# A change to a kernel

A Trainium2 kernel in Tile. Each change is traced through the code before it is run; then its result is given, and at the end why.

## The reference

~~~python
import numpy as np
import jax
import jax.numpy as jnp
def _softmax(x, axis=-1):
    return jax.nn.softmax(x, axis=axis)
def _gelu(x):
    return jax.nn.gelu(x, approximate=True)
def _silu(x):
    return jax.nn.silu(x)
def _sigmoid(x):
    return jax.nn.sigmoid(x)
def _layernorm(x, axis=-1, eps=1e-05):
    m = jnp.mean(x, axis=axis, keepdims=True)
    v = jnp.var(x, axis=axis, keepdims=True)
    return (x - m) / jnp.sqrt(v + eps)
def _scatter_add(tgt, idx, src, axis=0):
    return tgt.at[idx].add(src)
def _segment_sum(src, seg, n):
    return jax.ops.segment_sum(src, seg, n)
kernel_name = 'mk_gnn_preln_d2_gnn_r8_89a80f'
def setup_inputs(seed: int=0):
    np.random.seed(seed)
    _w = jnp.asarray
    def _rec_inputs():
        import jax
        import jax.numpy as jnp
        _gk = jax.random.key(seed)
        x = -0.0005121 + 1.001 * jax.random.normal(jax.random.fold_in(_gk, 1), (6250, 64), jnp.float32)
        _s = jax.random.randint(jax.random.fold_in(_gk, 2), (100000,), 0, 6250, jnp.int32)
        _d = jax.random.randint(jax.random.fold_in(_gk, 3), (100000,), 0, 6250, jnp.int32)
        _loop = jnp.arange(6250, dtype=jnp.int32)
        src = jnp.concatenate([_s, _d, _loop])
        dst = jnp.concatenate([_d, _s, _loop])
        _o = jnp.argsort(dst, stable=True)
        src = src[_o]
        dst = dst[_o]
        edge_attr_64 = 0.000189758 + 1.00013 * jax.random.normal(jax.random.fold_in(_gk, 11), (206250, 64), jnp.float32)
        edge_weight = jax.random.uniform(jax.random.fold_in(_gk, 13), (206250,), jnp.float32, 0.0, 0.999998)
        return (x, src, dst, edge_attr_64, edge_weight)
    x, src, dst, edge_attr_64, edge_weight = _rec_inputs()
    def _L0_gnn_setup():
        import jax, jax.numpy as jnp
        import numpy as np
        N, E = (6250, 100000)
        NODE_D, EDGE_D, HID = (64, 64, 64)
        key = jax.random.key(seed)
        ks = jax.random.split(key, 12)
        node_features = jax.random.normal(ks[0], (N, NODE_D), dtype=jnp.float32)
        edge_index = jax.random.randint(ks[1], (2, E), 0, N, dtype=jnp.int64)
        edge_features = jax.random.normal(ks[2], (E, EDGE_D), dtype=jnp.float32)
        s = 0.05
        W1 = jax.random.normal(ks[3], (NODE_D + EDGE_D, HID), dtype=jnp.float32) * s
        b1 = jax.random.normal(ks[4], (HID,), dtype=jnp.float32) * s
        W2 = jax.random.normal(ks[5], (HID, HID), dtype=jnp.float32) * s
        b2 = jax.random.normal(ks[6], (HID,), dtype=jnp.float32) * s
        U1 = jax.random.normal(ks[7], (NODE_D + HID, HID), dtype=jnp.float32) * s
        c1 = jax.random.normal(ks[8], (HID,), dtype=jnp.float32) * s
        U2 = jax.random.normal(ks[9], (HID, NODE_D), dtype=jnp.float32) * s
        c2 = jax.random.normal(ks[10], (NODE_D,), dtype=jnp.float32) * s
        return {'node_features': node_features, 'edge_index': edge_index, 'edge_features': edge_features, 'W1': W1, 'b1': b1, 'W2': W2, 'b2': b2, 'U1': U1, 'c1': c1, 'U2': U2, 'c2': c2}
    _L0_gnn_all = _L0_gnn_setup()
    _L0_gnn_in = {k: v for k, v in _L0_gnn_all.items() if k in ('W1', 'b1', 'W2', 'b2', 'U1', 'c1', 'U2', 'c2')}
    del _L0_gnn_all
    def _L1_gnn_setup():
        import jax, jax.numpy as jnp
        import numpy as np
        N_NODES = 6250
        N_EDGES = 100000
        D_FEAT = 64
        key = jax.random.key(seed)
        k1, k2, k3 = jax.random.split(key, 3)
        x = jax.random.normal(k1, (N_NODES, D_FEAT), dtype=jnp.float32)
        eidx = jax.random.randint(k2, (2, N_EDGES), 0, N_NODES, dtype=jnp.int64)
        enorm = jax.random.uniform(k3, (N_EDGES,), dtype=jnp.float32)
        return {'x': x, 'eidx': eidx, 'enorm': enorm}
    _L1_gnn_all = _L1_gnn_setup()
    _L1_gnn_in = {k: v for k, v in _L1_gnn_all.items() if k in ()}
    del _L1_gnn_all
    return {'x': x, 'src': src, 'dst': dst, 'edge_attr_64': edge_attr_64, 'edge_weight': edge_weight, 'L0_gnn_W1': _L0_gnn_in['W1'], 'L0_gnn_b1': _L0_gnn_in['b1'], 'L0_gnn_W2': _L0_gnn_in['W2'], 'L0_gnn_b2': _L0_gnn_in['b2'], 'L0_gnn_U1': _L0_gnn_in['U1'], 'L0_gnn_c1': _L0_gnn_in['c1'], 'L0_gnn_U2': _L0_gnn_in['U2'], 'L0_gnn_c2': _L0_gnn_in['c2']}
def reference(x, src, dst, edge_attr_64, edge_weight, L0_gnn_W1, L0_gnn_b1, L0_gnn_W2, L0_gnn_b2, L0_gnn_U1, L0_gnn_c1, L0_gnn_U2, L0_gnn_c2):
    import jax
    import jax.numpy as jnp
    def _L0_gnn_ref(node_features, edge_index, edge_features, W1, b1, W2, b2, U1, c1, U2, c2):
        import jax, jax.numpy as jnp
        import numpy as np
        N, E = (6250, 100000)
        NODE_D, EDGE_D, HID = (64, 64, 64)
        src = edge_index[0]
        dst = edge_index[1]
        src_features = node_features[src]
        msg_input = jnp.concatenate([src_features, edge_features], axis=-1)
        h = jax.nn.relu(msg_input @ W1 + b1)
        messages = h @ W2 + b2
        aggregated = jax.ops.segment_sum(messages, dst, num_segments=node_features.shape[0])
        update_input = jnp.concatenate([node_features, aggregated], axis=-1)
        g = jax.nn.relu(update_input @ U1 + c1)
        new_node_features = g @ U2 + c2
        return new_node_features
    def _L1_gnn_ref(x, eidx, enorm):
        import jax, jax.numpy as jnp
        import numpy as np
        N_NODES = 6250
        N_EDGES = 100000
        D_FEAT = 64
        sidx, tidx = (eidx[0], eidx[1])
        message = x[sidx] * enorm[:, None]
        res = jax.ops.segment_sum(message, tidx, num_segments=x.shape[0])
        return res
    edge_index = jnp.stack([src, dst])
    h = jnp.maximum(_layernorm(x, axis=-1), 0.0)
    x = x + _L0_gnn_ref(h, edge_index, edge_attr_64, L0_gnn_W1, L0_gnn_b1, L0_gnn_W2, L0_gnn_b2, L0_gnn_U1, L0_gnn_c1, L0_gnn_U2, L0_gnn_c2)
    h = jnp.maximum(_layernorm(x, axis=-1), 0.0)
    x = x + _L1_gnn_ref(h, edge_index, edge_weight)
    return x
_drawn_inputs = setup_inputs
def setup_inputs(seed=0):
    import zlib
    import numpy as np
    out = dict(_drawn_inputs(seed))
    spreads = {}
    factors = {'edge_attr_64': 3.034, 'L0_gnn_c1': 4.032, 'L0_gnn_b1': 2.75}
    for name, (base, spread) in spreads.items():
        noise = np.random.default_rng([zlib.crc32(name.encode()), seed]).standard_normal(out[name].shape)
        drawn = base * np.exp(spread * noise) if base else spread * noise
        out[name] = jnp.asarray(drawn.astype(out[name].dtype))
    for name, factor in factors.items():
        out[name] = (out[name] * factor).astype(out[name].dtype)
    return out
~~~

## The kernel

This version passes the check below. Parts that the changes do not touch are left out, as marked.

~~~python
from contextlib import ExitStack
import numpy as np
import concourse.bass as bass
from concourse import mybir
from concourse.masks import make_identity
from concourse._compat import with_exitstack
F32 = mybir.dt.float32
BF16 = mybir.dt.bfloat16
F16 = mybir.dt.float16
I16 = mybir.dt.int16
I32 = mybir.dt.int32
AF = mybir.ActivationFunctionType
ALU = mybir.AluOpType
AX = mybir.AxisListType
PSUM = bass.MemoryType.PSUM
DRAM = bass.MemoryType.DRAM
P = 128
D = 64
W = 64
CT = 16
HC = CT // 2
SC = 4 * CT
# ... lines 23 to 32 stand in the diff
CF = 2
TR = 11
GBUF = 5
FILL = 2
SLICE = 5
HP = 800
GB = (4, 4, 8, 8, 8, 8)
EQ = 231
A_END = 0.84
SINGLE = 3
QC = 4 * BC
UC = 64
# ... lines 45 to 47 left out
class Dims:
    def __init__(self, n, e):
        self.n, self.e = n, e
        self.nb = -(-n // P)
        self.np_ = self.nb * P
        self.t = -(-e // P)
        self.nch = -(-(self.t + 2) // CT)
# ... lines 55 to 110 left out
def gnn(ctx: ExitStack, tc, dm: Dims, a, out):
    nc = tc.nc
    NB, NPD, TP, NCH, NCK, NPR = dm.nb, dm.np_, dm.tp, dm.nch, dm.nchunk, dm.npair
    BANKS = dm.banks
    NPB = -(-NPR // P)
    NU = NPD // UC
    UPC = BC // UC
    cp = ctx.enter_context(tc.tile_pool(name="cp", bufs=1))
    dr = ctx.enter_context(tc.tile_pool(name="dr", bufs=1, space=DRAM))
    st = ctx.enter_context(tc.tile_pool(name="st", bufs=2))
    ident = cp.tile([P, P], F32, name="ident")
    make_identity(nc, ident)
    iot_i = cp.tile([P, P], I32, name="iot_i")
    nc.gpsimd.iota(iot_i, pattern=[[1, P]], base=0, channel_multiplier=0)
    pb98_i = cp.tile([P, NPB], I32, name="pb98_i")
    nc.gpsimd.iota(pb98_i, pattern=[[2 * NB * P, NPB]], base=0, channel_multiplier=2 * NB)
    cmp_i = cp.tile([P, NB], I32, name="cmp_i")
    nc.gpsimd.iota(cmp_i, pattern=[[P, NB]], base=0, channel_multiplier=1)
    iot = cp.tile([P, P], F32, name="iot")
    ident16 = cp.tile([P, P], F16, name="ident16")
    iot4 = cp.tile([P, P, 4], F16, name="iot4")
    iev4 = cp.tile([P, W // 2, 4], F16, name="iev4")
    ones = cp.tile([P, 1], F32, name="ones")
    nc.gpsimd.memset(ones, 1.0)
    ones16 = cp.tile([P, 1], F16, name="ones16")
    nc.gpsimd.memset(ones16, 1.0)
    pb98 = cp.tile([P, NPB], F32, name="pb98")
# ... lines 138 to 143 stand in the diff
    wb = cp.tile([D + 1, D], F32, name="wb")
# ... lines 145 to 158 stand in the diff
    etab = dr.tile([dm.ep, 3], F32, name="etab")
    JS = NB - SINGLE
    adr = [dr.tile([dm.cols(k) // UC, P, JS, UC], F32, name=f"adr{k}") for k in range(NCK)]
    asd = [dr.tile([P, SINGLE, min(QC, NPD - q)], F32, name=f"asd{q}") for q in range(0, NPD, QC)]
    def gather(to, table, idx):
        nc.gpsimd.indirect_dma_start(
            out=to, out_offset=None, in_=table, in_offset=bass.IndirectOffsetOnAxis(ap=idx, axis=0)
        )
    gp = ctx.enter_context(tc.tile_pool(name="gp", bufs=GBUF))
    ip = ctx.enter_context(tc.tile_pool(name="ip", bufs=2))
    srcs = {}
    def load_src(k):
        if k < dm.nsc:
            srcs[k] = ip.tile([P, SC], I32, tag="src", name="src")
            nc.scalar.dma_start(srcs[k], a["src_c"][k])
    def gathers(c):
        if c == 0:
            load_src(0)
# ... lines 177 to 185 stand in the diff
    for first, end, step in OFFS:
        for c in range(max(8, int(first * NCH)), int(end * NCH) - 1, step):
            lead[c] = min(step, c - offs[-1]) if offs else step
            offs.append(c)
    gs = {c: gathers(c) for c in range(raw)}
    def half(k):
        return slice((k % 2) * D, (k % 2) * D + D)
    def layer_norm(x, k, tag, pool, sq_tag):
        s = st.tile([P, k], F32, tag=f"{tag}s", name=f"{tag}s", bufs=3)
        nc.vector.tensor_reduce(s, x, axis=AX.X, op=ALU.add)
        nc.vector.tensor_scalar(s, s, -1.0 / D, None, op0=ALU.mult)
        nc.vector.tensor_tensor(x, x, s[:, :, None].to_broadcast([P, k, D]), op=ALU.add)
        yield
        sq = pool.tile([P, k, D], F32, tag=sq_tag, name="lnsq")
        nc.scalar.activation(sq, x, AF.Square)
        yield
        ve = st.tile([P, k], F32, tag=f"{tag}ve", name=f"{tag}ve")
        nc.vector.tensor_reduce(ve, sq, axis=AX.X, op=ALU.add)
        nc.vector.tensor_scalar(ve, ve, 1.0 / D, EPS, op0=ALU.mult, op1=ALU.add)
        yield
        sd = st.tile([P, k], F32, tag=f"{tag}sd", name=f"{tag}sd")
# ... lines 207 to 227 left out
    def rstd_end(mv, k, tag, ve, sd):
        r = root_end(k, tag, ve, sd)
        nm = st.tile([P, k], F32, tag=f"{tag}nm", name=f"{tag}nm")
        nc.vector.scalar_tensor_tensor(nm, mv[:, :, 0], -1.0, r, op0=ALU.mult, op1=ALU.mult)
        return r, nm
    def stats(mv, s, tag):
        bs = st.tile([P, 6], F32, tag=f"{tag}bs", name=f"{tag}bs", bufs=4)
        nc.vector.bn_stats(bs, s)
        nc.vector.bn_aggr(mv, bs)
    def update_loads(k, pool):
        b0, nb = BANKS[k]
        n0, nk = b0 * P, nb * P
        hb = pool.tile([D, BC], F32, tag="hb", name="hb", bufs=1)
        q0, q1 = b0 // 2 * P, -(-(b0 + nb) // 2) * P
        for r in range(2):
            if nb > 1 or b0 % 2 == r:
                nc.sync.dma_start(
                    hb[:, :nk].rearrange("d (q r n) -> d q r n", r=min(2, nb), n=P)[:, :, r if nb > 1 else 0, :],
                    htd[half(r), q0:q1].rearrange("d (q n) -> d q n", n=P),
                )
# ... lines 248 to 259 stand in the diff
            nc.tensor.matmul(
                pn[:, i * D : (i + 1) * D], gt[:, i * P : (i + 1) * P], u2c, start=True, stop=True
            )
        xs = xb[:, :nb, :]
        nc.vector.tensor_tensor(xs, pn[:, : nb * D].rearrange("p (b d) -> p b d", d=D), xs, op=ALU.add)
        mv = st.tile([P, nb, 2], F32, tag="umv", name="umv")
        for i in range(nb):
            stats(mv[:, i, :], xs[:, i, :], "u")
        rs = rstd_of(mv, nb, "u")
        r, nm = rs()
        for i in range(nb):
# ... lines 271 to 277 stand in the diff
        tc.tile_pool(name="pre", bufs=2) as pre,
        tc.tile_pool(name="prep", bufs=2, space=PSUM) as prep,
        tc.manual_schedule(engines={mybir.EngineType.DVE, mybir.EngineType.Activation, mybir.EngineType.PE}),
    ):
        x_nm = pre.tile([P, NB, D], F32, name="x_nm", bufs=1)
        groups = []
        for n in GB + (NB,):
            g0 = groups[-1][1] if groups else 0
            if g0 < NB:
                groups.append((g0, min(NB, g0 + n)))
        w1a, w1b = (cp.tile([P, P], F32, name=n) for n in ("w1a", "w1b"))
        for w in (w1a, w1b):
            nc.vector.memset(w, 0.0)
        warm = st.tile([P, 1], F32, tag="warm", name="warm", bufs=1)
        nc.scalar.activation(warm, ones, AF.Sqrt)
        def load_x(i):
            g0, g1 = groups[i]
            (nc.scalar if i % 2 else nc.sync).dma_start(x_nm[:, g0:g1, :], a["xb"][:, g0:g1, :])
        for i in range(len(groups)):
            load_x(i)
        for h in range(2):
# ... lines 299 to 304 stand in the diff
        nc.scalar.dma_start(wst, a["ws"].to_broadcast([P, TP]))
        for h in range(2):
            nc.sync.dma_start(w1b[half(h), half(h)], a["w1"][D : 2 * D])
        u1a = cp.tile([D, D], F32, name="u1a")
        nc.sync.dma_start(u1a, a["u1"][0:D])
        u1b = cp.tile([D, D], F32, name="u1b")
        nc.sync.dma_start(u1b, a["u1"][D : 2 * D])
        u2c = cp.tile([D + 1, D], F32, name="u2c")
        nc.sync.dma_start(u2c[:D], a["u2"])
        nc.sync.dma_start(u2c[D : D + 1], a["c2"])
        w2t = cp.tile([D, D + 1], F32, name="w2t")
        nc.sync.dma_start(w2t[:, :D], a["w2t"])
        nc.sync.dma_start(w2t[:, D : D + 1], a["b2"])
        c1 = cp.tile([D, 1], F32, name="c1")
# ... lines 319 to 323 left out
        def transpose(k):
            pt = prep.tile([P, BC], F32, tag="pt", name="pt", bufs=3)
            hb = hbs[k] = pre.tile([P, BC], F32, tag="hb", name="hb", bufs=3)
# ... lines 327 to 330 left out
            for n in (2, 1):
                js = [i for i, q in enumerate(pairs(k)) if q[1] == n]
                if js:
                    to = slice(js[0] * P, (js[-1] + 1) * P)
                    nc.scalar.copy(hb[: n * D, to], pt[: n * D, to])
                    nc.sync.dma_start(htd[: n * D, k * BC + to.start : k * BC + to.stop], hb[: n * D, to])
        def table(k):
            n8 = min(NB, 8 * k + 8) - 8 * k
            hb = hbs.pop(k)
            pp = prep.tile([P, 8, D], F32, tag="pp", name="pp")
            for i, (b, n) in enumerate(pairs(k)):
                nc.tensor.matmul(
                    pp[:, 2 * i : 2 * i + n, :],
                    hb[: n * D, i * P : (i + 1) * P],
                    w1a[: n * D, : n * D],
# ... lines 346 to 348 left out
            tb = pre.tile([P, 8, D], F32, tag="tb", name="tb", bufs=3)
            nc.vector.tensor_tensor(
                tb[:, :n8, :], pp[:, :n8, :], b1b[:, None, :].to_broadcast([P, n8, D]), op=ALU.add
            )
# ... lines 353 to 358 stand in the diff
        for i in range(len(groups) + 3):
            step(i)
            step(i)
            step(i - 1)
# ... lines 363 to 370 left out
        assert kp == NK8
        nc.vector.tensor_copy(iot, iot_i)
        nc.vector.tensor_tensor(dsr16, di, wst, op=ALU.subtract)
        nc.vector.tensor_copy(iot4, iot[:, :, None].to_broadcast([P, P, 4]))
        nc.vector.tensor_scalar(iev4, iot4[:, : W // 2, :], 2.0, None, op0=ALU.mult)
        nc.vector.tensor_copy(ident16, ident)
        nc.vector.tensor_copy(pb98, pb98_i)
        nc.vector.tensor_copy(cmp16, cmp_i[:, :, None].to_broadcast([P, NB, 4]))
# ... lines 379 to 387 stand in the diff
            nc.vector.tensor_reduce(f1, v, axis=AX.X, op=red)
            nc.vector.tensor_scalar(fl[:, j : j + 1], f1, lim, None, op0=op)
        flag(0, dsr16, ALU.min, ALU.is_lt, 0.0)
        flag(1, dsr16, ALU.max, ALU.is_ge, float(W))
    def edge_tables(pool):
        nq = -(-TP // EQ)
        mm = pool.tile([P, 3, nq], F32, tag="mm", name="mm", bufs=1)
        for q in range(nq):
            x0, x1 = q * EQ, min(TP, (q + 1) * EQ)
            n = x1 - x0
            t = pool.tile([P, 8 * EQ + 1], F32, tag="ar", name="et")
# ... lines 399 to 402 left out
            nc.scalar.dma_start(dri, a["dst_r"][:, x0 : x1 + 1])
            nc.scalar.dma_start(sri, a["src_r"][:, x0:x1])
            nc.scalar.dma_start(wri, a["w_r"][:, x0:x1])
            nc.vector.tensor_scalar(hi, sri, 7, None, op0=ALU.arith_shift_right)
            nc.vector.scalar_tensor_tensor(e3[:, :, 1], dri[:, :n], float(NB), hi, op0=ALU.mult, op1=ALU.add)
# ... lines 408 to 415 left out
        for j, (red, op, lim) in enumerate(
            ((ALU.min, ALU.is_lt, 0.0), (ALU.min, ALU.is_le, -WMAX), (ALU.max, ALU.is_ge, WMAX))
        ):
# ... lines 419 to 421 left out
    def windows(t, starts, unit):
        s, w = int(dm.ws[t]) // unit, W // unit
        res = []
        for k in range(len(starts) - 1):
            x0, x1 = max(s, starts[k]), min(s + w, starts[k + 1])
# ... lines 427 to 429 left out
    nwin, pwin = {}, {}
    last = {}
    node_starts = [b0 * P for b0, _ in BANKS] + [NPD]
    pair_starts = list(range(0, NPR, BC)) + [NPR]
    for t in range(TP):
        nwin[t] = windows(t, node_starts, 1)
        for k, x0, x1, o in windows(t, pair_starts, 2):
            pwin.setdefault(k, []).append((t, x0, x1, o))
        for k, *_ in nwin[t]:
            last[k] = t
    with ExitStack() as fs:
        pool = lambda n, b, **k: fs.enter_context(tc.tile_pool(name=n, bufs=b, **k))
        ep = pool("ep", 4)
        op = pool("op", 2)
        og = pool("og", 2)
        late = ExitStack()
        ar = late.enter_context(tc.tile_pool(name="ar", bufs=AR))
        pp, lp, sg = (late.enter_context(tc.tile_pool(name=n, bufs=2)) for n in ("ppp", "lp", "sg"))
        psq = pool("psq", 1, space=PSUM)
        psg = pool("psg", 1, space=PSUM)
        psa = pool("psa", 2, space=PSUM)
# ... lines 451 to 469 stand in the diff
            ps = psd.tile([P, BC], F32, tag="pd", name="pr")
            groups = {}
            for t, *rest in pwin[k]:
                groups.setdefault(t // (4 * CT), []).append((t, *rest))
# ... lines 474 to 480 stand in the diff
                    .rearrange("p (q i) -> p q i", i=4)[:, :, None, :]
                    .to_broadcast([P, n // 4, W // 2, 4]),
                    iev4[:, None, :, :].to_broadcast([P, n // 4, W // 2, 4]),
                    op=ALU.is_lt,
                )
                for t, x0, x1, o in ws:
                    j = t - g * 4 * CT
                    nc.tensor.matmul(
                        ps[0:1, x0:x1],
                        ones16,
                        cm[:, j // 4, o : o + x1 - x0, j % 4],
                        start=new,
                        stop=True,
                        skip_group_check=True,
                    )
                    new = False
            bs = pp.tile([1, BC], F32, tag="bs", name="bs", bufs=1)
            nc.sync.dma_start(bs[:, :n_], a["base"][:, BC * k : BC * k + n_])
            nc.vector.tensor_tensor(bs[:, :n_], ps[0:1, :n_], bs[:, :n_], op=ALU.add)
            pc = psw.tile([P, BC], F32, tag="pw", name="pc")
            for i in range(-(-n_ // P)):
                m = min(P, n_ - i * P)
                nc.tensor.matmul(pc[:m, i : i + 1], bs[:, i * P : i * P + m], ones[0:1], start=True, stop=True)
                b = k * BC // P + i
                nc.vector.tensor_scalar(
# ... lines 506 to 511 stand in the diff
            gather(pg[:m].rearrange("p e c -> p (e c)"), etab, rpi[:m, b : b + 1])
            ets[b] = pg
        def pair_block(b):
            m = min(P, NPR - b * P)
            pg = ets[b]
            p16 = pp.tile([P, 4, P], F16, tag="p16", name="p16")
            nc.vector.tensor_copy(p16[:m, 0, :], pg[:m, :, 0])
            nc.vector.tensor_scalar(
                p16[:m, 1, :], pg[:m, :, 1], pb98[:m, b : b + 1], 2000.0, op0=ALU.subtract, op1=ALU.min
            )
            nc.vector.tensor_scalar(p16[:m, 2, :], pg[:m, :, 2], WS, None, op0=ALU.mult)
# ... lines 523 to 530 stand in the diff
                nc.tensor.transpose(pt[:, s, :m], p16[:m, s, :], ident16[:m, :m])
            et = pp.tile([P, 4, P], F16, tag="et", name="et")
            nc.scalar.copy(et[:, :, :m], pt[:, :, :m])
            ets[b] = et
        done_banks = 0
# ... lines 536 to 546 left out
        def batch(u, h):
# ... lines 548 to 572 left out
            for q in range(4):
                fill(FILL)
                ps = psw.tile([P, NB, 8], F32, tag="pw", name="pw")
                for i in range(4):
                    to = ps[:, :, 2 * i : 2 * i + 2].rearrange("p h d -> p d h")
                    for s, w in enumerate(wh):
                        nc.tensor.matmul(
# ... lines 580 to 584 left out
                            skip_group_check=True,
# ... lines 586 to 599 left out
        def direct(u):
# ... lines 601 to 603 left out
            if nj:
# ... lines 605 to 609 left out
                to = outt[half(c), c // 2, ul * UC : (ul + 1) * UC]
# ... lines 611 to 629 left out
                t = (tail or ar).tile([P, 4 * UPC, UC], F32, tag="ar", name="ar")
# ... lines 631 to 648 left out
        def dense(item, v):
            b, parts = item
            j0, nj = BANKS[b]
            for p in sorted({c // 2 for cs in parts for c in cs}):
                two = [c for cs in parts for c in cs if c // 2 == p]
                pd = psd.tile([P, BC], F32, tag="pd", name="pd")
                for j in range(nj):
                    for c in two:
                        n = dm.cols(c)
                        nc.tensor.matmul(
                            pd[half(c), :n], h2[:, j0 + j, :], v[c][:, :, j, :], start=j == 0, stop=j == nj - 1
                        )
                    yield
                if len(two) == 2 and dm.cols(two[1]) == BC:
                    to = outt[:, two[0] // 2, :]
                    nc.vector.tensor_tensor(to, pd, to, op=ALU.add)
                else:
                    for c in two:
                        to = outt[half(c), c // 2, : dm.cols(c)]
                        nc.vector.tensor_tensor(to, pd[half(c), : dm.cols(c)], to, op=ALU.add)
        def finish(k, ac):
            nonlocal done_banks
# ... lines 671 to 678 stand in the diff
            for i in range(nb):
                nc.tensor.matmul(pd[half(c), i * P : (i + 1) * P], xb[:, i, :], ident, start=True, stop=True)
            done_banks = k + 1
            if not tail:
                queue.extend((k, c) for c in stored if avail[c] <= k < dm.single)
            to = outt[half(c), c // 2, o : o + nk]
            nc.vector.tensor_tensor(to, pd[half(c), :nk], to, op=ALU.add)
        def raw_rows(gh):
            for _ in layer_norm(gh, HC, "r", ar, "ar"):
                pass
            to = ar.tile([P, HC // 2 * P], F32, tag="ar", name="rawt")
            pt = psw.tile([P, BC], F32, tag="pw", name="pt")
            for i in range(HC // 2):
# ... lines 692 to 698 stand in the diff
        NPK = -(-NPR // BC)
        loads = []
        def tiles_of(c, h):
            n = max(0, min(HC, dm.t - c * CT - h * HC))
            return n, (n - OFF if c in offs and h == 1 else n)
        def load_ea(c, h):
            if c < NCH:
                n = HC // 2 * P
                eas[c, h] = ep.tile([P, n], F32, tag="ea", name="ea")
                i = nc.sync.dma_start(eas[c, h], a["ea_t"][c, :, h * n : (h + 1) * n]).ins
                with tc.issue_after(i):
                    some_loads((TL + h) // 2 if tail else 1)
        def q_products(c, h):
            n, ng = tiles_of(c, h)
            if not n:
# ... lines 714 to 763 stand in the diff
                    )
        k32s = {}
        def load_keys(c):
            n = OFF * P
            e0 = ((c + 1) * CT - OFF) * P
            k32s[c] = og.tile([P, n], I32, tag="k32", name="k32", bufs=1)
            nc.sync.dma_start(
                k32s[c], a["src_r"].rearrange("p t -> (p t)")[None, e0 : e0 + n].to_broadcast([P, n])
            )
        def product_gather(c):
            n = OFF * P
            k32 = k32s.pop(c)
            k16 = og.tile([P, n], I16, tag="k16", name="k16", bufs=1)
            nc.scalar.copy(k16, k32)
            kq = k16.rearrange("p (q i) -> p q i", i=4)[:, None, :, :]
            ps = psg.tile([P, n], F32, tag="pg", name="pgt")
            parts = list(range(0, NB, HG))
            for q, b0 in enumerate(parts):
                m = min(HG, NB - b0)
                sh = [P, m, n // 4, 4]
                o = og.tile([P, HG, n // 4, 4], F16, tag="ohg", name="ohg")
# ... lines 785 to 804 left out
            g = og.tile([P, n], F32, tag="gtt", name="gtt", bufs=1)
# ... lines 806 to 855 left out
        for c in range(NCH):
# ... lines 857 to 859 left out
            with tc.high_priority(offset=HP):
# ... lines 861 to 866 left out
                for k in sorted(acc):
                    assert len(acc) <= 2
                    if last[k] < (c + 1) * CT or c == NCH - 1:
                        finish(k, acc.pop(k))
# ... lines 871 to 874 left out
            if c == 0:
                edge_tables(ar)
# ... lines 877 to 879 left out
            for u in units:
# ... lines 881 to 884 left out
                store(u)
                fill(100)
                fills.append(direct(u))
            while gathered < min(NPB, 4 * min(c + 1, NPK)) and 4 * (gathered - 1) <= upto[c]:
# ... lines 889 to 895 stand in the diff
                    pace = -(-NPS // lead[o])
            advance_products(pace)
            for o in offs:
                if c + 1 + lead[o] == o:
# ... lines 900 to 902 left out
            for k in range(len(BANKS)):
                if k >= done_banks and k not in fin and last[k] < (c + 2) * CT and len(uloads) < 2:
                    uloads[k] = update_loads(k, op)
                    fin.add(k)
# ... lines 907 to 923 left out
    with ExitStack() as ss:
        sp = ss.enter_context(tc.tile_pool(name="sp", bufs=1))
        psg = ss.enter_context(tc.tile_pool(name="psg", bufs=2, space=PSUM))
        pss = ss.enter_context(tc.tile_pool(name="pss", bufs=2, space=PSUM))
        f1 = sp.tile([P, 1], F32, name="f1")
        nc.vector.tensor_reduce(f1, fl, axis=AX.X, op=ALU.add)
# ... lines 930 to 936 stand in the diff
            bas_i = sp.tile([P, NB], I32, name="bas_i")
            nc.gpsimd.iota(bas_i, pattern=[[P, NB]], base=0, channel_multiplier=0)
            bas = sp.tile([P, NB], F32, name="bas")
            nc.vector.tensor_copy(bas, bas_i)
# ... lines 941 to 944 left out
            src_i = sp.tile([P, dm.nsc, SC], I32, name="src_i")
            nc.sync.dma_start(src_i, a["src_c"].rearrange("s p t -> p s t"))
            src_i = src_i.rearrange("p s t -> p (s t)")
            def one(first, cols, i, ea):
                r = sp.tile([P, D + 1], F32, tag="r", name="r")
                nc.vector.memset(r[:, D : D + 1], 1.0)
                g = sp.tile([P, D], F32, tag="sg", name="sg")
                gather(g, tab if first else tab2, cols["ic"][:, i : i + 1])
                if first:
                    pq = pss.tile([P, BC], F32, tag="pd", name="pq")
# ... lines 955 to 961 stand in the diff
                db = sp.tile([P, NB], F32, tag="db", name="db")
                nc.vector.tensor_tensor(db, cols["dc"][:, i : i + 1].to_broadcast([P, NB]), bas, op=ALU.subtract)
                for b0 in range(0, NB, BG):
                    b1 = min(NB, b0 + BG)
                    oh = sp.tile([P, BG, P], F32, tag="soh", name="soh", bufs=2)
                    nc.vector.tensor_tensor(
                        oh[:, : b1 - b0],
                        db[:, b0:b1, None].to_broadcast([P, b1 - b0, P]),
                        iot[:, None, :].to_broadcast([P, b1 - b0, P]),
# ... lines 971 to 973 left out
                    for b in range(b0, b1):
                        nc.tensor.matmul(pg[:, b - b0, :], oh[:, b - b0, :], r, start=True, stop=True)
                    nc.vector.tensor_tensor(agg[:, b0:b1, :], pg[:, : b1 - b0, :], agg[:, b0:b1, :], op=ALU.add)
            def slow(first):
                nc.vector.memset(agg, 0.0)
                with tc.For_i(0, TP, CT) as t0:
                    ea = None
                    if first:
                        ea = sp.tile([P, HC * P], F32, tag="sea", name="sea")
                        nc.sync.dma_start(ea, a["ea_t"].rearrange("c f e -> (c f) e")[bass.ds(t0 * (P // CT), P), :])
                    cols = {}
                    for nm, dt, v in (("ic", I32, src_i), ("dc", F32, dst_i), ("wc", F32, w_f)):
                        cols[nm] = sp.tile([P, CT], dt, tag=nm, name=nm)
                        nc.vector.tensor_copy(cols[nm], v[:, bass.ds(t0, CT)])
                    for i in range(CT):
                        one(first, cols, i, ea)
                for k, (b0, nb) in enumerate(BANKS):
                    n0, nk = b0 * P, nb * P
                    hb, xb = update_loads(k, sp)
                    if not first:
                        nc.sync.dma_start(
                            xb[:, :nb, :], xtab[n0 : n0 + nk, :].rearrange("(b p) d -> p b d", p=P)
                        )
                        ab = agg[:, b0 : b0 + nb, :D]
                        nc.vector.tensor_tensor(ab, ab, xb[:, :nb, :], op=ALU.add)
                    pt = psg.tile([P, BC], F32, tag="pg", name="pt")
                    for i in range(nb):
                        nc.tensor.transpose(pt[: D + 1, i * P : (i + 1) * P], agg[:, b0 + i, :], ident)
# ... lines 1002 to 1008 stand in the diff
            slow(True)
            slow(False)
def arrays_of(inputs, dm):
    f = lambda k: np.ascontiguousarray(inputs[k])
    arrays = host_inputs(f("x"), f("src"), f("dst"), f("edge_attr_64"), f("edge_weight"), dm)
    arrays["w1"] = f("L0_gnn_W1")
    arrays["w2t"] = np.ascontiguousarray(f("L0_gnn_W2").T)
# ... lines 1016 to 1022 left out
def nodes_of(o, dm):
    o = o.reshape(2, D, -1, BC).transpose(2, 0, 3, 1).reshape(-1, D)
# ... lines 1025 to 1031 left out
    dm = Dims(n, inputs["src"].shape[0])
# ... lines 1033 to 1043 left out
~~~

## The check

Each version is built for the chip and then run in the instruction-level simulator with its race detector on. The run must end, and the outputs must be finite and agree with the reference within bounds. A version can fail by a data race, a semaphore race, a deadlock, NaN or inf, wrong values, a read of memory that it has not written, or a refusal by the build. The simulator fills memory that was never written with NaN and refuses most reads of bytes that still belong to an earlier tile. Tile gives a tile its slot at its first write; tiles of one tag take their slots in the order in which the code first writes them, while other ready work may be reordered; a deadlock over slots is found when the kernel is built.

## Change 1, to the kernel above

~~~diff
--- before.py
+++ after.py
@@ -23,10 +23,14 @@
 RAW = 3
 BC = 512
 HG = 3
+LOV = 0
+RTS = 3
 OFF = 4
 OFFS = ((0.12, 1.0, 6),)
 NACT = 5
-PMAX = 60000.0
+RS = 2.0**7
+RMAX = 60000.0
+HI = 1.0 - 2.0**-11
 AR = 4
 TL = 4
 LAG = 5
@@ -138,6 +142,13 @@
     cmp16 = cp.tile([P, NB, 4], I16, name="cmp16")
     cneg = cp.tile([P, NB], F32, name="cneg")
     two_i = cp.tile([P, D], F32, name="two_i")
+    minus16 = cp.tile([P, P], F16, name="minus16")
+    onesr = cp.tile([1, P], F32, name="onesr")
+    nc.gpsimd.memset(onesr, 1.0)
+    degs = cp.tile([P, NPB, 3], F32, name="degs")
+    nc.gpsimd.memset(degs, 0.0)
+    wb2 = cp.tile([P, D], F32, name="wb2")
+    bub = cp.tile([P, D], F32, name="bub")
     dsr16 = cp.tile([P, TP], F16, name="dsr16")
     outt = cp.tile([P, (NCK + 1) // 2, BC], F32, name="outt")
     h2 = cp.tile([P, NB, D], F32, name="h2")
@@ -145,14 +156,11 @@
     gt = cp.tile([D + 1, BC], F32, name="gt")
     nc.gpsimd.memset(gt[D : D + 1], 1.0)
     bad_i = cp.tile([1, 1], I32, name="bad_i")
-    fl = cp.tile([P, 9 + NPB], F32, name="fl")
+    fl = cp.tile([P, 6 + NPB + len(BANKS)], F32, name="fl")
     nc.gpsimd.memset(fl, 0.0)
-    rts = []
-    for j in range(3):
-        r = cp.tile([P, HC, D + 1], F32, name=f"rt{j}")
-        nc.gpsimd.memset(r[:, :, D : D + 1], 1.0)
-        rts.append(r)
+    rts = [cp.tile([P, HC, 2, D], F16, name=f"rt{j}") for j in range(RTS)]
     tab = dr.tile([NPD, D], F32, name="tab")
+    tabs = dr.tile([NPD, 2 * D], F16, name="tabs")
     tab2 = dr.tile([NPD, D], F32, name="tab2")
     xtab = dr.tile([NPD, D], F32, name="xtab")
     htd = dr.tile([P, -(-NB // 2) * P], F32, name="htd")
@@ -177,9 +185,11 @@
         if c * CT % SC == CT:
             load_src(c * CT // SC + 1)
         g = gp.tile([P, CT, D], F32, tag="g", name="g")
+        if c >= raw:
+            g = g.bitcast(F16)
         for i in range(min(CT - OFF if c in offs else CT, dm.t - c * CT)):
             t = c * CT + i
-            gather(g[:, i, :], a["x"] if c < raw else tab, srcs[t // SC][:, t % SC : t % SC + 1])
+            gather(g[:, i, :], a["x"] if c < raw else tabs, srcs[t // SC][:, t % SC : t % SC + 1])
         return g
     raw = min(RAW, dm.t // CT)
     offs, lead = [], {}
@@ -248,12 +258,27 @@
         xb = pool.tile([P, 4, D], F32, tag="xb", name="xb")
         nc.sync.dma_start(xb[:, :nb, :], a["xb"][:, b0 : b0 + nb, :])
         return hb, xb
-    def update(k, aggt, hb, xb, psp, slow=False):
+    def update(k, aggt, hb, xb, psp, fast=True):
         b0, nb = BANKS[k]
         n0, nk = b0 * P, nb * P
         ps = psp.tile([P, BC], F32, tag="pd", name="pu")
-        nc.tensor.matmul(ps[:D, :nk], wb, aggt, start=True, stop=False)
-        nc.tensor.matmul(ps[:D, :nk], u1a, hb[:, :nk], start=False, stop=True)
+        nc.tensor.matmul(ps[:D, :nk], wb2 if fast else wb, aggt, start=True, stop=False, skip_group_check=True)
+        for b in range(b0 // 2, (b0 + nb + 1) // 2) if fast else ():
+            p0, p1 = max(0, n0 // 2 - b * P), min(P, (n0 + nk) // 2 - b * P)
+            to = ps[:D, :nk].rearrange("f (p d) -> f p d", d=2)
+            q = b * P + p0 - n0 // 2
+            for d in range(2):
+                db = st.tile([P, D], F32, tag="db", name="db")
+                nc.scalar.activation(db, bub, AF.Copy, scale=degs[:, b, 1 + d : 2 + d])
+                nc.tensor.matmul(
+                    to[:, q : q + p1 - p0, d],
+                    db,
+                    ident[:, p0:p1],
+                    start=False,
+                    stop=False,
+                    skip_group_check=True,
+                )
+        nc.tensor.matmul(ps[:D, :nk], u1a, hb[:, :nk], start=False, stop=True, skip_group_check=True)
         nc.scalar.activation(gt[:D, :nk], ps[:D, :nk], AF.Relu, bias=c1)
         pn = psp.tile([P, BC], F32, tag="pd", name="pn")
         for i in range(nb):
@@ -271,7 +296,7 @@
             nc.scalar.activation(
                 h2[:, b0 + i, :], xs[:, i, :], AF.Relu, bias=nm[:, i : i + 1], scale=r[:, i : i + 1]
             )
-        if slow:
+        if not fast:
             for to, v in ((tab2, h2[:, b0 : b0 + nb, :]), (xtab, xs)):
                 nc.sync.dma_start(to[n0 : n0 + nk, :].rearrange("(b p) d -> p b d", p=P), v)
     with (
@@ -299,6 +324,7 @@
             nc.sync.dma_start(w1a[half(h), half(h)], a["w1"][0:D])
         b1b = cp.tile([P, D], F32, name="b1b")
         nc.sync.dma_start(b1b, a["b1"].to_broadcast([P, D]))
+        b1r = cp.tile([1, HC, D], F32, name="b1r")
         di = pre.tile([P, TP], I32, name="di", bufs=1)
         nc.scalar.dma_start(di, a["dst_t"])
         wst = pre.tile([P, TP], F32, name="wst", bufs=1)
@@ -353,6 +379,15 @@
             nc.sync.dma_start(
                 tab[8 * k * P : (8 * k + n8) * P, :].rearrange("(b p) d -> p b d", p=P), tb[:, :n8, :]
             )
+            t2 = pre.tile([P, 8, 2, D], F16, tag="t2", name="t2", bufs=3)
+            nc.scalar.activation(t2[:, :n8, 0, :], tb[:, :n8, :], AF.Copy, scale=RS)
+            nc.vector.scalar_tensor_tensor(
+                t2[:, :n8, 1, :], tb[:, :n8, :], RS, t2[:, :n8, 0, :], op0=ALU.mult, op1=ALU.subtract
+            )
+            nc.sync.dma_start(
+                tabs[8 * k * P : (8 * k + n8) * P, :].rearrange("(b p) d -> p b d", p=P),
+                t2[:, :n8].rearrange("p b s d -> p b (s d)"),
+            )
         lns = [layer_norm(x_nm[:, g0:g1, :], g1 - g0, f"l{i}", pre, "lnsq") for i, (g0, g1) in enumerate(groups)]
         step = lambda i: next(lns[i], None) if 0 <= i < len(lns) else None
         kt = kp = 0
@@ -379,9 +414,17 @@
         nc.vector.tensor_scalar(cneg, cmp_i, -1.0, None, op0=ALU.mult)
         for h in range(2):
             nc.vector.tensor_copy(two_i[half(h), :], ident[half(h), half(h)])
-        psw = prep.tile([D + 1, D], F32, name="psw", bufs=1)
-        nc.tensor.matmul(psw, w2t, u1b, start=True, stop=True)
-        nc.vector.tensor_copy(wb, psw)
+        nc.vector.tensor_scalar(minus16, ident, -1.0, None, op0=ALU.mult)
+        nc.vector.tensor_scalar(w1b, w1b, RS, None, op0=ALU.mult)
+        nc.vector.tensor_scalar(b1r, b1b[0:1, None, :].to_broadcast([1, HC, D]), RS, None, op0=ALU.mult)
+        psw = prep.tile([P, 3, D], F32, name="psw", bufs=1)
+        nc.tensor.matmul(psw[: D + 1, 0, :], w2t, u1b, start=True, stop=True)
+        nc.vector.tensor_copy(wb, psw[: D + 1, 0, :])
+        for h in range(2):
+            nc.tensor.matmul(psw[half(h), 1, :], w2t[:, :D], u1b, start=True, stop=True)
+        nc.vector.tensor_scalar(wb2, psw[:, 1, :], 1 / RS, None, op0=ALU.mult)
+        nc.tensor.matmul(psw[:, 2, :], w2t[:, D : D + 1].to_broadcast([D, P]), u1b, start=True, stop=True)
+        nc.vector.tensor_copy(bub, psw[:, 2, :])
         nc.vector.memset(outt, 0.0)
         f1 = pre.tile([P, 1], F32, name="f1", bufs=1)
         def flag(j, v, red, op, lim):
@@ -451,19 +494,19 @@
         psw = pool("psw", 2, space=PSUM)
         psd = pool("psd", 2, space=PSUM)
         tab16 = og.tile([P, NB, 2, D], F16, name="tab16", bufs=1)
-        def split_table():
-            for q, b0 in enumerate(range(0, NB, 32)):
+        def load_table():
+            for b0 in range(0, NB, 32):
                 n = min(32, NB - b0)
-                t = ar.tile([P, 32, D], F32, tag="ar", name="tbl")[:, :n, :]
-                nc.sync.dma_start(t, tab[b0 * P : (b0 + n) * P, :].rearrange("(b p) d -> p b d", p=P))
-                for j, (red, op, lim) in enumerate(((ALU.min, ALU.is_le, -PMAX), (ALU.max, ALU.is_ge, PMAX))):
-                    f1 = og.tile([P, 1], F32, tag="f1", name="f1")
-                    nc.vector.tensor_reduce(f1, t, axis=AX.XY, op=red)
-                    nc.vector.tensor_scalar(fl[:, 5 + 2 * q + j : 6 + 2 * q + j], f1, lim, None, op0=op)
-                nc.vector.tensor_scalar(t, t, PMAX, -PMAX, op0=ALU.min, op1=ALU.max)
-                t16 = tab16[:, b0 : b0 + n]
-                nc.scalar.copy(t16[:, :, 0, :], t)
-                nc.vector.tensor_tensor(t16[:, :, 1, :], t, t16[:, :, 0, :], op=ALU.subtract)
+                t16 = tab16[:, b0 : b0 + n].rearrange("p b s d -> p b (s d)")
+                nc.sync.dma_start(t16, tabs[b0 * P : (b0 + n) * P, :].rearrange("(b p) d -> p b d", p=P))
+                yield
+        def table_range():
+            t = ar.tile([P, 32 * D], F32, tag="ar", name="sqs").bitcast(BF16)
+            f1 = og.tile([P, 1], F32, tag="f1", name="f1")
+            nc.scalar.activation(
+                t[:, : NB * D].rearrange("p (b d) -> p b d", d=D), tab16[:, :, 0, :], AF.Square, accum_out=f1
+            )
+            nc.vector.tensor_scalar(fl[:, 5:6], f1, RMAX * RMAX, None, op0=ALU.is_gt)
         rpi = cp.tile([P, NPB], I32, name="rpi")
         def row_starts(k):
             n_ = min(BC, NPR - BC * k)
@@ -474,7 +517,8 @@
             new = True
             for g, ws in groups.items():
                 n = min(4 * CT, TP - g * 4 * CT)
-                cm = op.tile([P, CT, W // 2, 4], F16, tag="oh", name="cm")
+                cm = ar.tile([P, 32 * D], F32, tag="ar", name="cm").bitcast(F16)
+                cm = cm.rearrange("p (q w i) -> p q w i", w=W // 2, i=4)
                 nc.vector.tensor_tensor(
                     cm[:, : n // 4],
                     dsr16[:, g * 4 * CT : g * 4 * CT + n]
@@ -506,6 +550,7 @@
                     rpi[:m, b : b + 1], pc[:m, i : i + 1], float(dm.ep - P), 0.0, op0=ALU.min, op1=ALU.max
                 )
         ets = {}
+        degrees = set()
         def pair_gather(b):
             m = min(P, NPR - b * P)
             pg = pp.tile([P, P, 3], F32, tag="pg", name="pg")
@@ -523,8 +568,21 @@
             nc.vector.scalar_tensor_tensor(
                 p16[:m, 3, :], pg[:m, :, 2], WS, p16[:m, 2, :], op0=ALU.mult, op1=ALU.subtract
             )
+            kc = pp.tile([P, P], F16, tag="kc", name="kc")
+            for d in range(2):
+                nc.vector.tensor_scalar(
+                    kc[:m],
+                    p16[:m, 1, :],
+                    float(NB * (2 - d)),
+                    None,
+                    op0=ALU.is_lt,
+                    op1=ALU.add,
+                    accum_out=degs[:m, b, d : d + 1],
+                )
+            nc.vector.tensor_tensor(degs[:m, b, 2:3], degs[:m, b, 0:1], degs[:m, b, 1:2], op=ALU.subtract)
+            degrees.add(b)
             nc.vector.tensor_scalar(
-                fl[:m, 9 + b : 10 + b], p16[:m, 1, P - 1 : P], float(2 * NB), None, op0=ALU.is_lt
+                fl[:m, 6 + b : 7 + b], p16[:m, 1, P - 1 : P], float(2 * NB), None, op0=ALU.is_lt
             )
             pt = psw.tile([P, 4, P], F16, tag="pw", name="pt16")
             for s in range(4):
@@ -671,8 +729,17 @@
             b0, nb = BANKS[k]
             nk = nb * P
             hb, xb = uloads.pop(k)
-            ag = op.tile([D + 1, BC], F32, tag="ag", name="ag", bufs=1)
-            nc.scalar.copy(ag[:, :nk], ac[: D + 1, :nk])
+            assert all(b in degrees for b in range(b0 // 2, (b0 + nb + 1) // 2))
+            ag = op.tile([P, BC], F32, tag="ag", name="ag", bufs=1)
+            nc.scalar.copy(ag[:, :nk], ac[:, :nk])
+            ok = op.tile([P, BC], BF16, tag="ok", name="ok", bufs=1)
+            fn = st.tile([P, 1], F32, tag="fn", name="fn")
+            nc.vector.tensor_scalar(
+                ok[:, :nk], ag[:, :nk], RMAX, None, op0=ALU.is_le, op1=ALU.add, accum_out=fn
+            )
+            nc.vector.tensor_scalar(
+                fl[:, 6 + NPB + k : 7 + NPB + k], fn, float(nk), None, op0=ALU.is_lt
+            )
             update(k, ag[:, :nk], hb, xb, psd)
             c, o = divmod(b0 * P, BC)
             pd = psd.tile([P, BC], F32, tag="pd", name="pd")
@@ -692,7 +759,7 @@
                 nc.tensor.transpose(
                     pt[:, i * P : (i + 1) * P], gh[:, 2 * i : 2 * i + 2, :].rearrange("p t d -> p (t d)"), ident
                 )
-            nc.scalar.copy(to, pt)
+            nc.scalar.activation(to, pt, AF.Copy, scale=RS)
             return to
         gtt = {}
         acc, uloads, eas, ohs, pqs = {}, {}, {}, {}, {}
@@ -714,50 +781,65 @@
                 return
             while ng < n and c not in gtt:
                 advance_products(1)
-            rt_ = raw_rows(gs[c][:, h * HC : h * HC + n, :]) if c < raw else None
+            gh = gs[c][:, h * HC : h * HC + n] if c < raw else gs[c][:, h * HC : h * HC + ng]
+            rt_ = raw_rows(gh) if c < raw else None
             pq = pqs[c, h] = psq.tile([P, HC, D], F32, tag="pq", name="pq")
+            def mm(to, l, r_, start=False):
+                nc.tensor.matmul(to, l, r_, start=start, stop=True, skip_group_check=True)
             for i in range(-(-n // 2)):
-                to = pq[:, 2 * i : 2 * i + 2, :]
-                nc.tensor.matmul(to, eas[c, h][:, i * P : (i + 1) * P], w1b, start=True, stop=c >= raw, skip_group_check=2 * i >= ng)
+                mm(pq[:, 2 * i : 2 * i + 2, :], eas[c, h][:, i * P : (i + 1) * P], w1b, True)
                 if c < raw:
-                    nc.tensor.matmul(to, rt_[:, i * P : (i + 1) * P], w1a, start=False, stop=True)
+                    mm(pq[:, 2 * i : 2 * i + 2, :], rt_[:, i * P : (i + 1) * P], w1a)
                 for j in range(2 * i, 2 * i + 2) if 2 * i >= ng else ():
                     o = (j - ng) * P
-                    nc.tensor.matmul(pq[:, j, :], gtt[c][:, o : o + P], two_i, start=False, stop=True, skip_group_check=True)
+                    mm(pq[:, j, :], gtt[c][:, o : o + P], two_i)
+            if c < raw:
+                mm(pq[:, :n, :], onesr, b1r[:, :n, :])
+            else:
+                for s in range(2):
+                    mm(pq[:, :ng, :], ident16, gh[:, :, s * D : (s + 1) * D])
         def messages(c, h):
             n, ng = tiles_of(c, h)
             if not n:
                 return
-            gh = gs[c][:, h * HC : h * HC + n, :]
             pq = pqs.pop((c, h))
             r = rts[(2 * c + h) % len(rts)]
-            add = b1b[:, None, :].to_broadcast([P, n, D]) if c < raw else gh[:, :ng]
-            nc.vector.tensor_tensor(gh[:, :ng], pq[:, :ng], add, op=ALU.add)
-            nc.scalar.activation(r[:, :ng, :D], gh[:, :ng], AF.Relu)
-            if ng < n:
-                nc.scalar.activation(r[:, ng:n, :D], pq[:, ng:n], AF.Relu)
+            if LOV and (2 * c + h) % LOV == 0:
+                nc.scalar.activation(r[:, :n, 0, :], pq[:, :n], AF.Relu)
+                nc.vector.scalar_tensor_tensor(
+                    r[:, :n, 1, :], pq[:, :n], 0.0, r[:, :n, 0, :], op0=ALU.max, op1=ALU.subtract
+                )
+            else:
+                nc.scalar.activation(r[:, :n, 0, :], pq[:, :n], AF.Relu, scale=HI)
+                nc.tensor.matmul(
+                    pq[:, :n], minus16, r[:, :n, 0, :], start=False, stop=True, skip_group_check=True
+                )
+                nc.scalar.activation(r[:, :n, 1, :], pq[:, :n], AF.Relu)
         def one_hots(c):
-            nt = min(CT, dm.t - c * CT)
-            ohs[c] = op.tile([P, CT, W], F32, tag="oh", name="oh")
+            nq = -(-min(CT, dm.t - c * CT) // 4)
+            ohs[c] = op.tile([P, CT // 4, W, 4], F16, tag="oh", name="oh")
+            sh = [P, nq, W, 4]
             nc.vector.tensor_tensor(
-                ohs[c][:, :nt],
-                dsr16[:, c * CT : c * CT + nt, None].to_broadcast([P, nt, W]),
-                iot[:, None, :W].to_broadcast([P, nt, W]),
+                ohs[c][:, :nq],
+                dsr16[:, c * CT : c * CT + 4 * nq]
+                .rearrange("p (q i) -> p q i", i=4)[:, :, None, :]
+                .to_broadcast(sh),
+                iot4[:, None, :W, :].to_broadcast(sh),
                 op=ALU.is_equal,
             )
         def sums(c, h):
             n, _ = tiles_of(c, h)
             r = rts[(2 * c + h) % len(rts)]
             for i in range(n):
-                t = c * CT + h * HC + i
-                for k, x0, x1, o in nwin[t]:
+                j = h * HC + i
+                for k, x0, x1, o in nwin[c * CT + j]:
                     new = k not in acc
                     if new:
                         acc[k] = psa.tile([P, BC], F32, tag="acc", name="acc")
                     nc.tensor.matmul(
-                        acc[k][: D + 1, x0:x1],
-                        r[:, i, :],
-                        ohs[c][:, h * HC + i, o : o + x1 - x0],
+                        acc[k][:, x0:x1],
+                        r[:, i].rearrange("p s d -> p (s d)"),
+                        ohs[c][:, j // 4, o : o + x1 - x0, j % 4],
                         start=new,
                         stop=True,
                         skip_group_check=True,
@@ -889,7 +971,9 @@
                 pair_gather(gathered)
                 gathered += 1
             if offs and c == max(0, offs[0] - lead[offs[0]] - 3):
-                split_table()
+                for _ in load_table():
+                    pass
+                table_range()
             for o in offs:
                 if c + lead[o] == o:
                     pgs.append(product_gather(o))
@@ -930,7 +1014,7 @@
         pb = pss.tile([P, BC], F32, tag="pd", name="pb")
         nc.tensor.matmul(pb[0:1, 0:1], f1, ones, start=True, stop=True)
         nc.vector.tensor_copy(bad_i, pb[0:1, 0:1])
-        bad = nc.values_load(bad_i[0:1, 0:1], min_val=0, max_val=P * (9 + NPB))
+        bad = nc.values_load(bad_i[0:1, 0:1], min_val=0, max_val=P * (6 + NPB + len(BANKS)))
         with tc.If(bad != 0):
             agg = sp.tile([P, NB, D + 1], F32, name="agg")
             BG = 7
@@ -955,7 +1039,7 @@
                     nc.tensor.matmul(
                         pq[:, :D], ea[half(i), i // 2 * P : i // 2 * P + P], w1b[half(i), half(i)], start=True, stop=True
                     )
-                    nc.vector.tensor_tensor(g, pq[:, :D], g, op=ALU.add)
+                    nc.vector.scalar_tensor_tensor(g, pq[:, :D], 1 / RS, g, op0=ALU.mult, op1=ALU.add)
                     nc.scalar.activation(r[:, :D], g, AF.Relu)
                 else:
                     nc.vector.tensor_tensor(r[:, :D], g, cols["wc"][:, i : i + 1].to_broadcast([P, D]), op=ALU.mult)
@@ -1002,7 +1086,7 @@
                     ag = sp.tile([D + 1, BC], F32, tag="sag", name="sag")
                     nc.vector.tensor_copy(ag[:, :nk], pt[: D + 1, :nk])
                     if first:
-                        update(k, ag[:, :nk], hb, xb, pss, slow=True)
+                        update(k, ag[:, :nk], hb, xb, pss, fast=False)
                     else:
                         k_, o = divmod(n0, BC)
                         nc.sync.dma_start(out[half(k_), k_ // 2, o : o + nk], ag[:D, :nk])
~~~

### Trace

1. The diff, hunk by hunk.
- Constants: `LOV`, `RTS`, `RS`, `RMAX` and `HI` are added and `PMAX` goes.
- `cp` gains `minus16`, `onesr`, `degs`, `wb2` and `bub`. `fl` becomes `6 + NPB + len(BANKS)` wide. `rts` become F16 `[P, HC, 2, D]` without the ones column. DRAM gains `tabs`.
- `gathers`: `g` is bitcast to F16 for `c >= raw` and filled from `tabs`.
- `update`: `wb2` plus degree matmuls on the fast path.
- Prologue: `b1r`, `t2`, a store to `tabs`, `w1b` scaled by `RS`, and a wider `psw`.
- `load_table` and `table_range` replace `split_table`. `cm` moves from tag `oh` to tag `ar`.
- `pair_block` fills `degs`. `finish` widens `ag` and adds a range flag.
- `raw_rows` scales by `RS`.
- `q_products` now adds bias or table rows by matmul over all of `pq`. `messages` subtracts in PSUM. `one_hots` and `sums` go to F16.
- Fallback: the `bad` bound, `1 / RS`, and `fast=False`.

2. Sizes. N = 6250 gives NB = 49 and NPD = 6272. Edges 206250 give t = 1612 and NCH = ceil(1614/16) = 101. RAW = 3 gives raw = 3. HC = 8. The last chunk, c = 100, has 12 tiles.

3. `fl` columns: 0 and 1 are dst flags, 5 is the table range, 6+b the pairs, and 6+NPB+k the banks. The last is 6 + NPB + len(BANKS) - 1, inside the tile. The writer of the edge flags is partly left out; columns 2 to 4 remain free for its three flags. The memset covers all columns.

4. Does the gather row fit? `g` is `[P, 16, 64]` F32, 256 bytes per tile row. As F16 it is `[P, 16, 128]`, also 256 bytes, and `tabs` rows are 2*64 F16 = 256 bytes. `t2[:, :n8, 0, :]` is the rounded value and `t2[:, :n8, 1, :]` the remainder, so the halves `s * D` onward match what `q_products` reads. This closes.

5. Are new operands written first? `b1r` comes from `b1b[0:1, None, :]` after that DMA, on one partition. `onesr` is memset. `minus16` comes from `ident`. `wb2` takes both halves of `psw[:, 1, :]`, and `bub` takes all 128 partitions of `psw[:, 2, :]`. Each of those `psw` matmuls is one start-and-stop product with nothing added later, so clearing another region's bits does not matter, since a clear leaves data in place. `rts[...][:, :n]` is written in both halves before `sums` reads `r[:, i]` for i < n.

6. The degree term. For one pair, `degs[..., 0]` counts keys below 98 and `degs[..., 1]` below 49; column 2 is the difference. Then `scale=degs[:, b, 1 + d : 2 + d]` picks the first node's count at d = 0 and the second's at d = 1. Unwritten partitions of the last block are zero by the memset. In `update`, the first matmul starts over all `:nk` columns and everything after has `start=False` inside those columns, so every add meets a set bit. For b0 = 4, n0 = 512, n0 // 2 = 256, b runs 2 and 3, and q = 0 and 128: correct columns. The placement of `pair_block` against the new assert in `finish` rests on left-out lines.

7. Views. `ar` tiles of 32*64 F32 are 8192 bytes: BF16 gives 4096 elements against 49*64 = 3136, and F16 gives q = 32 against at most 16 used. The `oh` tile falls from 4096 to 2048 bytes. In `one_hots` at c = 100, nq = 3 and columns 1600 to 1611 are read, inside `dsr16`. `sums` indexes `j // 4` and `j % 4`, matching the layout. The matmul there is F16 by F16 and writes all 128 partitions of `acc`, which `finish` reads. This closes.

8. `q_products`. `pq` is `[P, HC, D]` F32: 8*64*4 = 2048 bytes, exactly one PSUM bank. The pair loop does `mm(pq[:, 2 * i : 2 * i + 2, :], eas..., w1b, True)`, that is start=True for each i. Formerly every later add to a pair followed at once, before the next pair's start. Now for c >= raw the adds come after the loop: `mm(pq[:, :ng, :], ident16, gh[:, :, s * D : (s + 1) * D])` with start=False.
Take c = 3, h = 0, n = ng = 8 (not in `offs`, which begins no lower than 8):
- i = 0: start clears the bank's bits, writes columns 0 to 127, sets their bits.
- i = 1: start clears all 512 columns' bits and sets 128 to 255.
- i = 2: the same, leaving only 256 to 383 set.
- i = 3: the same, leaving only 384 to 511 set.
- s = 0 add over 0 to 511: columns 384 to 511 add; columns 0 to 383 have clear bits and are overwritten.
- s = 1 now adds everywhere.
The Trainium skill's PSUM page states that a `first_mm` matmul clears the written-bits of the whole 2 KiB bank in the quadrants it writes, whichever bytes it writes, and that a matmul without it overwrites where the bit is clear.

9. Could the simulator clear only the written columns? The passing code tells. `sums` starts `acc[k]` only once (`start=new`), in a window of at most W = 64 columns, and reaches the other columns of a 512-column bank with start=False. `psa` has 2 slots for the many entries of `BANKS`, so a reused slot holds set bits from an earlier accumulation. If a start cleared only its own window, the other columns would add onto old sums. That version passes, so clearing is bank-wide. The suspicion stands.

10. Does a reordering save it? The adds cover columns written by every pair matmul, so they follow all four. Whichever pair starts last, only its 128 columns keep set bits. Six of eight tiles lose the edge product in each full half.

11. Raw chunks: the `rt_` products are added immediately, but the bias `mm(pq[:, :n, :], onesr, b1r[:, :n, :])` follows the loop. At i = 3 the first 384 columns' bits are clear, so the bias replaces both products there.

12. Half h = 1 of a chunk in `offs`: n = 8, ng = 4. The `two_i` adds come before the next start, so those values survive; columns 0 to 255 lose the edge product. Then `minus16` in `messages` meets clear bits in columns 256 to 383 and writes -hi, whose Relu is 0: only the low part is lost there.

13. Effect on the result. The affected messages become relu of the table row alone (which includes b1), times RS, without the edge_attr product. That product has a spread near 3.034 * 0.05 * 8 = 1.2, so it is not rounding. All values stay finite and small against 60000, so neither `table_range` nor the `finish` flag sends the work to the fallback. The pairs carry `skip_group_check=True`, so no group check is left on them.

14. Weighing. The table, degree and one-hot changes close on the printed lines; the assert in `finish` is the only open point, on left-out lines. The bank-wide clear by each pair's start, followed by late adds over all of `pq`, is met on every schedule from the first chunk and drops most edge products. It raises no error of its own, so the forecast is finite outputs that disagree with the reference.

Verdict before the run: it gives wrong values (chance of passing: 4 in 100).

### Result

The version gave wrong values.

~~~text
output 0 (6250, 64): relative error 3.224e-01 (under 2e-2 is asked for); farthest at (5418, 39): 36.534732818603516 for 58.24897766113281
~~~

## Trying a fix

Steps 8 and 11 found it: each pair's start in `q_products` clears the bank's bits before the late adds, giving the relative error 3.224e-01 and 36.53 for 58.25 at (5418, 39). Only the bank's first product may start; moving the adds back would undo the change.

~~~diff
--- before.py
+++ after.py
@@ -788,5 +788,5 @@
                 nc.tensor.matmul(to, l, r_, start=start, stop=True, skip_group_check=True)
             for i in range(-(-n // 2)):
-                mm(pq[:, 2 * i : 2 * i + 2, :], eas[c, h][:, i * P : (i + 1) * P], w1b, True)
+                mm(pq[:, 2 * i : 2 * i + 2, :], eas[c, h][:, i * P : (i + 1) * P], w1b, i == 0)
                 if c < raw:
                     mm(pq[:, 2 * i : 2 * i + 2, :], rt_[:, i * P : (i + 1) * P], w1a)
~~~

The start at i = 0 clears the whole bank; later pairs overwrite under clear bits and set them, so bias, table rows, `two_i` and `minus16` all add. The order of the start before the other pairs is needed, as `sums` already needs it for `acc`. No space or matmul count changes. A hidden error in the F16 split or in `degs` remains possible, but the printed arithmetic closes, so a pass is likely. Chance of passing: 90 in 100.

The patched version passed the check.

The run confirms that one start per bank brings the outputs within bounds; the patched version was not run on a chip. The patch cures the fault and gives up no part of the change. "moving the adds back would undo the change" is too wide: adding table rows or bias pair by pair would undo only their grouping, not the F16 table. The other hunks passed only together.

## Why change 1 failed

The rule comes from the Trainium skill's PSUM page: a matmul that starts a group clears the written-bits, not the data, of its whole 2 KiB bank in the quadrants it writes; one that does not start a group overwrites where the bit is clear. Before the change each pair's additions by matmul came before the next start, and the gathered table rows or the bias were added by VectorE. A chip would be harmed too: the page reports the lost partial sum as measured, without an error.

The trace in hindsight. Step 8 decided it, tracing the bits through four starts and the late addition. Three sentences are too wide. Step 10's "each full half" does not fit the second halves of chunks in `offs`, where step 12 rightly counts only four tiles without the edge product. Nor do the late adds there cover columns written by every pair matmul, as step 10 says: they cover `pq[:, :ng, :]`, the first two pairs. Step 13's "table row alone" does not fit raw chunks, where by step 11 only the bias remains.

Step 9's argument from `psa` reuse leans on unseen lines around `acc`; the skill page carries the rule without it. The second effects in steps 11 and 12 vanish with the repair. The patched version also settles the open doubt of step 6: the assert in `finish` holds.

To carry over. When additions to a PSUM bank are moved behind a loop that fills it piece by piece, check that no matmul after the first into the same bank and quadrants starts a group, because each later start makes the delayed additions overwrite the earlier pieces.
